# A change to a kernel

A Trainium2 kernel in raw Bass. Each change is traced through the code before it is run; then its result is given, and at the end why.

## The inputs

The reference program's inputs, by name, type and shape:

~~~text
x: float32 [256, 512]
src: int32 [4096]
dst: int32 [4096]
edge_weight: float32 [4096]
L0_gnn_W: float32 [512, 512]
L0_gnn_b: float32 [512]
L0_gnn_diffusion_weights: float32 [4]
L0_ffn_gw1: float32 [512, 256]
L0_ffn_gb1: float32 [256]
L0_ffn_gw2: float32 [256, 8]
L0_ffn_gb2: float32 [8]
L0_ffn_we1: float32 [8, 512, 1024]
L0_ffn_be1: float32 [8, 1024]
L0_ffn_we2: float32 [8, 1024, 512]
L0_ffn_be2: float32 [8, 512]
L1_gnn_weight: float32 [512, 512]
L1_gnn_bias: float32 [512]
L1_ffn_Wr: float32 [8, 512]
L1_ffn_W1: float32 [8, 64, 512]
L1_ffn_W2: float32 [8, 512, 64]
L2_gnn_alpha: float32 [1]
L2_gnn_beta: float32 [1]
L2_gnn_sigma: float32 [1]
L2_ffn_Wg: float32 [512, 16]
L2_ffn_bg: float32 [16]
L2_ffn_We: float32 [16, 512, 512]
L2_ffn_be: float32 [16, 512]
L3_gnn_W: float32 [512, 1024]
L3_gnn_b: float32 [512]
L3_ffn_Wr: float32 [512, 8]
L3_ffn_br: float32 [8]
L3_ffn_W1: float32 [8, 512, 64]
L3_ffn_b1: float32 [8, 64]
L3_ffn_W2: float32 [8, 64, 512]
L3_ffn_b2: float32 [8, 512]
~~~

## The kernel

This version passes the check below. Parts that the changes do not touch are left out, as marked.

~~~python
from contextlib import ExitStack
import concourse.bass as bass
from concourse import mybir
ALU = mybir.AluOpType
ACT = mybir.ActivationFunctionType
F32 = mybir.dt.float32
F32R = mybir.dt.float32r
BF16 = mybir.dt.bfloat16
I32 = mybir.dt.int32
U32 = mybir.dt.uint32
AX_X = mybir.AxisListType.X
P = 128
N = 256
NT = N // P
D = 512
DC = D // P
EDGES = 4096
EC = EDGES // P
EU = 4
HU = 8
EXPERTS = 8
H0 = 1024
HC = H0 // P
PIECES = HC // 2
LN_EPS = 1e-5
NORM_FLOOR = 1e-12
DIFFUSION_STEPS = 3
SMOOTH_STEPS = 10
GATES2 = 16
def build(nc, x, src, dst, edge_weight, L0_gnn_W, L0_gnn_b, L0_gnn_diffusion_weights, L0_ffn_gw1, L0_ffn_gb1,
# ... lines 31 to 34 left out
    with ExitStack() as ctx:
        def sb(name, shape, dt=F32):
            return ctx.enter_context(nc.sbuf_tensor(name, shape, dt))
        sems = {}
        def sig(name):
            if name not in sems:
                sems[name] = ctx.enter_context(nc.semaphore(name))
            return sems[name]
# ... lines 43 to 45 left out
        GIVEN = {
# ... lines 47 to 56 left out
        def at(stage, name, n):
            given = GIVEN[name]
            return sig(name), n + sum(k for s, k in given.items() if every.index(s) < every.index(stage))
        with ExitStack() as outside_experts:
            def early(name, shape):
                return outside_experts.enter_context(nc.sbuf_tensor(name, shape, F32))
            w0 = early("w0", [P, DC, D])
            w1_raw = early("w1_raw", [P, DC, D])
            loopT = early("loopT", [P, NT, N])
            loop = early("loop", [P, NT, N])
            loopTs = early("loopTs", [P, NT, N])
            twoT = early("twoT", [P, NT, N])
        w2_hi = sb("w2_hi", [P, PIECES, D], F32R)
        w2_lo = sb("w2_lo", [P, PIECES, D], F32R)
        hid_hi = sb("hid_hi", [P, HC, P], F32R)
        hid_lo = sb("hid_lo", [P, HC, P], F32R)
        X = sb("X", [P, NT, D])
        xn = sb("xn", [P, NT, D])
        xnT = sb("xnT", [P, DC, N])
        wide = sb("wide", [P, HC, N])
        halves = wide[:].rearrange("p k n -> p (k n)").rearrange("p (h t d) -> p h t d", h=2, t=NT)
        hid0 = wide[:, 0:HC // 2, :].rearrange("p k (h n) -> p (k h) n", n=P)
        spare = halves[:, 0]
        other = halves[:, 1]
        cur = sb("cur", [P, NT, D])
        acc = sb("acc", [P, NT, D])
        supT = sb("supT", [P, DC, N])
        gathT, gathT2 = (other[:, b, :].rearrange("p (c n) -> p c n", c=DC) for b in range(2))
        pickT = acc[:, 0, 0:N].rearrange("p (t n) -> p t n", t=NT)
        pickT2 = acc[:, 1, 0:N].rearrange("p (t n) -> p t n", t=NT)
        put2 = acc[:, 0, N:2 * N]
        y2 = cur[:, 0, :]
        touched = acc[:, 1, N:N + 8]
        put = sb("put", [P, 2, N], F32R)
        be1_now = sb("be1_now", [P, HC])
# ... lines 92 to 97 left out
        ident = sb("ident", [P, P])
        ones = sb("ones", [P, P])
        iota = sb("iota", [P, N], BF16)
# ... lines 101 to 109 left out
        hot_sr = sb("hot_sr", [P, EU, N], F32R)
        hot_dw = sb("hot_dw", [P, EU, 2 * N], F32R)
        cnt = sb("cnt", [P, NT, N])
        adj = sb("adj", [P, NT, N])
        adj_sum = sb("adj_sum", [P, NT])
        adj_inv = sb("adj_inv", [P, NT])
        wgt = sb("wgt", [P, NT, N])
        wgtT = sb("wgtT", [P, NT, N])
        mean_w = sb("mean_w", [P, NT, N])
        deg_inv = sb("deg_inv", [P, N])
        diff_w = sb("diff_w", [P, DIFFUSION_STEPS + 1])
        bias_rows = sb("bias_rows", [70, P])
        bias_cols = sb("bias_cols", [P, 70])
        gb2_b = sb("gb2_b", [P, EXPERTS])
# ... lines 124 to 152 left out
        cwT = sb("cwT", [EXPERTS, N])
        chosen = sb("chosen", [P, NT, EXPERTS], BF16)
        slot = sb("slot", [P, NT, EXPERTS])
        before = sb("before", [P, 4, 4 + EXPERTS])
        plan = sb("plan", [P, 2, EXPERTS], I32)
        off_diag = sb("off_diag", [P, NT, N])
        norm_diag = sb("norm_diag", [P, NT, P])
        cross = supT[:, 0:2, :]
        sim = supT[:, 2:4, :]
        sup = sb("sup", [P, NT, N])
        scaled, scaled2, poly = loop, loopT, twoT
        sc = sb("sc", [P, 16])
        norm = sb("norm", [P, NT])
        r2 = sb("r2", [P, NT])
        rb = sb("rb", [P, NT])
        meanT = sb("meanT", [P, DC])
# ... lines 169 to 184 left out
        PS = ctx.enter_context(nc.psum_tensor("PS", [P, 8, 512], F32))
        WARM = {'F0': 6, 'G0': 8, 'G1a': 8, 'G1b': 4, 'cwT': 5, 'G2a': 12, 'G2b': 12, 'F2a': 6, 'F2b': 10, 'F2c': 5, 'G3': 10}
        TR, OUT, SMALL, HID0, HID = 0, 2, 4, 4, 6
        YB, GB = 6, 7
# ... lines 189 to 191 left out
            def load(to, of, name):
                sp.dma_start(to, of).then_inc(sig(name), 16)
            def load_expert(e, u):
                load(we1_ring[u], L0_ffn_we1[bass.ds(e, 1)].rearrange("a (c p) n -> p (a c) n", p=P), f"ld_we1_slot{u}")
                load(we2_ring[u], L0_ffn_we2[bass.ds(e, 1)].rearrange("a (k p) n -> p (a k) n", p=P), f"ld_we2_slot{u}")
# ... lines 197 to 255 left out
        def _(pool):
            g = nc.gpsimd
            g.iota(iota[:], [[1, N]], base=0, channel_multiplier=0,
                   allow_small_or_imprecise_dtypes=True).then_inc(sig("const_iota"), 1)
            g.memset(ident[:], 0.0).then_inc(sig("pool_fill"), 1)
            g.memset(ones[:], 1.0).then_inc(sig("pool_fill"), 1)
            g.memset(neg_half[:], -0.5).then_inc(sig("pool_fill"), 1)
            pool.wait_ge(sig("pool_fill"), 3)
            g.affine_select(out=ident[:], in_=ident[:], compare_op=ALU.not_equal, fill=1.0, base=0,
                            pattern=[[-1, P]], channel_multiplier=1).then_inc(sig("const_ident"), 1)
            def inverse_std(s):
                for t in range(NT):
                    pool.wait_ge(*at(s, "var", t + 1))
                    g.tensor_scalar(rstd[:, t:t + 1], mv[:, t, 1:2], LN_EPS, None, ALU.add).then_inc(sig("var_eps"), 1)
                    pool.wait_ge(sig("var_eps"), NT * every.index(s) + t + 1)
                    g.tensor_tensor(rstd[:, t:t + 1], rstd[:, t:t + 1], neg_half[:, t:t + 1],
                                    ALU.pow).then_inc(sig("rstd"), 1)
# ... lines 273 to 276 left out
            g.memset(before[:], 0.0).then_inc(sig("const_upto"), 1)
            pool.wait_ge(sig("const_upto"), 1)
            g.affine_select(out=upto[:], in_=ones_b[:], compare_op=ALU.is_ge, fill=0.0, base=0,
                            pattern=[[1, P]], channel_multiplier=-1).then_inc(sig("const_upto"), 1)
            g.memset(spread[:], 1.0).then_inc(sig("const_spread"), 1)
            g.memset(off_diag[:], 1.0).then_inc(sig("const_mask"), 1)
            pool.wait_ge(sig("const_spread"), 1)
            g.affine_select(out=spread[:], in_=spread[:], compare_op=ALU.is_ge, fill=0.0, base=0,
                            pattern=[[1, D]], channel_multiplier=-64).then_inc(sig("const_spread"), 1)
            pool.wait_ge(sig("const_spread"), 2)
            g.affine_select(out=spread[:], in_=spread[:], compare_op=ALU.is_ge, fill=0.0, base=63,
                            pattern=[[-1, D]], channel_multiplier=64).then_inc(sig("const_spread"), 1)
            pool.wait_ge(sig("const_mask"), 1)
            for t in range(NT):
                g.affine_select(out=off_diag[:, t, :], in_=off_diag[:, t, :], compare_op=ALU.not_equal, fill=0.0,
                                base=t * P, pattern=[[-1, N]], channel_multiplier=1).then_inc(sig("const_mask"), 1)
            for s in ("F0", "G1", "F1", "G2"):
                inverse_std(s)
            pool.wait_ge(sig("G2_sumsq"), NT)
            g.tensor_scalar(rs[:], sm[:], NORM_FLOOR, None, ALU.max).then_inc(sig("G2_floored"), 1)
            pool.wait_ge(sig("G2_floored"), 1)
            g.tensor_tensor(rs[:], rs[:], neg_half[:], ALU.pow).then_inc(sig("G2_rnorm"), 1)
            for s in ("F2", "G3", "F3"):
                inverse_std(s)
        @block.vector
        def _(dve):
            v = nc.vector
            own = [0]
            def done(ins):
                own[0] += 1
                ins.then_inc(sig("dve_own"), 1)
                dve.wait_ge(sig("dve_own"), own[0])
            def row_stats(t):
                done(v.bn_stats(bn[:, t, :], X[:, t, :]))
                v.bn_aggr(mv[:, t, :], bn[:, t, :]).then_inc(sig("var"), 1)
            def normalise(s, t):
                dve.wait_ge(*at(s, "rstd", t + 1))
                v.tensor_scalar(xn[:, t, :], X[:, t, :], mv[:, t, 0:1], rstd[:, t:t + 1],
                                ALU.subtract, ALU.mult).then_inc(sig("xn"), 1)
            def norm_tile(s, t):
                row_stats(t)
                normalise(s, t)
# ... lines 319 to 351 left out
            def take_cwT(s, t):
                dve.wait_ge(*at(s, "cwT_ps", t + 1))
                v.tensor_copy(cwT[:, t * P:(t + 1) * P], PS[0:EXPERTS, SMALL + t, 0:P]).then_inc(sig("cwT"), 1)
            def take_support(s):
                dve.wait_ge(*at(s, "supT_ps", 1))
                v.tensor_copy(supT[:, 0:2, :], PS[:, TR, :]).then_inc(sig("supT0"), 1)
# ... lines 358 to 363 left out
            def one_hots(i):
                for u in range(HU):
                    v.tensor_scalar(hot_s8[:, bass.ds(i, 1), u], iota[:], ends8[:, 0, bass.ds(i, 1), u], None,
                                    ALU.is_equal)
                    v.tensor_scalar(hot_d8[:, bass.ds(i, 1), u], iota[:], ends8[:, 1, bass.ds(i, 1), u], None,
                                    ALU.is_equal).then_inc(sig("hot"), 1)
# ... lines 370 to 378 left out
            def take_h(t):
                dve.wait_ge(sig("G0_h"), t + 1)
                v.tensor_tensor(cur[:, t, :], PS[:, OUT + t, :], b0_b[:], ALU.add).then_inc(sig("G0_cur"), 1)
# ... lines 382 to 435 left out
                top2("F0", t, gb2_b, True)
            dve.wait_ge(sig("F0_place"), 1)
            place = PS[:, GB, 0:NT * EXPERTS].rearrange("p (t e) -> p t e", t=NT)
            done(v.tensor_tensor(slot[:], place, chosen[:], ALU.mult))
            v.tensor_scalar(before[:, 0, 4:4 + EXPERTS], PS[:, GB, 2 * EXPERTS:3 * EXPERTS], float(P), None, ALU.is_gt)
            done(v.tensor_scalar(slot[:], slot[:], -1.0, None, ALU.add))
            def pick_tokens(e):
                for t in range(NT):
                    ins = v.tensor_scalar(pickT[:, t, :], iota[:, 0:P], slot[:, t, bass.ds(e, 1)], None, ALU.is_equal)
                ins.then_inc(sig("F0_pickT"), 1)
            pick_tokens(0)
            for t in range(NT):
                take_cwT("F0", t)
            v.tensor_copy(plan[:, 0, :], before[:, 0, 4:4 + EXPERTS])
            done(v.tensor_tensor(before[:, 1, 4:4 + EXPERTS], before[:, 0, 3:3 + EXPERTS],
# ... lines 451 to 461 left out
            def weighted(g):
                for u in range(EU):
                    v.tensor_scalar(hot_sr[:, u, :], iota[:], ends[:, 0, bass.ds(g, 1), u], None, ALU.is_equal)
                    v.tensor_scalar(hot_dw[:, u, 0:N], iota[:], ends[:, 1, bass.ds(g, 1), u],
                                    hi[:, bass.ds(g, 1), u], ALU.is_equal, ALU.mult)
                    v.tensor_scalar(hot_dw[:, u, N:2 * N], iota[:], ends[:, 1, bass.ds(g, 1), u],
                                    lo[:, bass.ds(g, 1), u], ALU.is_equal, ALU.mult).then_inc(sig("hotw"), 1)
            weighted(0)
            dve.wait_ge(sig("F0_plan"), 1)
            def add_block(e):
                for t in range(NT):
                    ins = v.scalar_tensor_tensor(X[:, t, :], in0=PS[:, OUT + t, :], scalar=cw[:, t, bass.ds(e, 1)],
                                                 in1=X[:, t, :], op0=ALU.mult, op1=ALU.add)
                return ins
            def add_expert(e):
                dve.wait_ge(sig("F0_scattered"), e + 1)
                dve.wait_ge(sig("F0_added"), e + 1)
                add_block(e).then_inc(sig("F0_added"), 1)
            def weights_lo(u, k, e):
                dve.wait_ge(sig("F0_w2_hi"), e * HC + (k + 1))
                v.tensor_tensor(w2_lo[:, k % PIECES, :], we2_ring[u][:, k, :], w2_hi[:, k % PIECES, :].bitcast(F32),
                                ALU.subtract).then_inc(sig("F0_w2_lo"), 1)
            def hidden_lo(h, e):
                dve.wait_ge(sig("F0_hid_hi"), e * 2 + (h + 1))
                half = slice(h * HC // 2, (h + 1) * HC // 2)
                v.tensor_tensor(hid_lo[:, half, :], hid0[:, half, :], hid_hi[:, half, :].bitcast(F32),
                                ALU.subtract).then_inc(sig("F0_hid_lo"), 1)
            def expert(g, u, first=False, last=False):
                e = g * 2 + u
                second = dve.value_load(plan[0:1, 0, bass.ds(e, 1)], min_val=0, max_val=1)
                s = dve.value_load(plan[0:1, 1, bass.ds(e, 1)], min_val=0, max_val=EXPERTS)
                if not last:
                    dve.wait_ge(sig("F0_gath_ps"), e * 2 + 2)
                    pick_tokens(e + 1)
                for k in range(PIECES):
                    weights_lo(u, k, e)
                hidden_lo(0, e)
                if not first:
                    add_expert(e - 1)
                else:
                    for t in range(NT):
                        dve.wait_ge(*at("F0", "out", t + 1))
                        ins = v.tensor_tensor(X[:, t, :], PS[:, OUT + t, :], X[:, t, :], ALU.add)
                    ins.then_inc(sig("F0_added"), 1)
                hidden_lo(1, e)
                for k in range(PIECES, HC):
                    weights_lo(u, k, e)
                dve.wait_ge(sig("F0_w2_used"), e * HC + HC)
                dve.wait_ge(sig("F0_y_hi"), e + 1)
                v.tensor_tensor(y_lo[:], PS[:, YB, :], y_hi[:].bitcast(F32), ALU.subtract).then_inc(sig("F0_y_lo"), 1)
                with dve.If(second > 0):
                    for t in range(NT):
                        ins = v.tensor_scalar(pickT2[:, t, :], iota[:, P:2 * P], slot[:, t, bass.ds(e, 1)], None,
                                              ALU.is_equal)
                    ins.then_inc(sig("second_dve"), 1)
                    dve.wait_ge(sig("second_pe"), s * 5 + 5)
                    dve.wait_ge(sig("F0_added"), e + 1)
                    add_block(e).then_inc(sig("second_dve"), 1)
                    dve.wait_ge(sig("second_dve"), s * 2 + 2)
                    v.memset(touched, 0.0)
                if not last:
                    dve.wait_ge(sig("hotw_used"), e * EU + EU)
                    weighted(e + 1)
            expert(0, 0, first=True)
            expert(0, 1)
            with dve.Fori(1, EXPERTS // 2 - 1) as i:
                for u in range(2):
                    expert(i, u)
            for u in range(2):
                expert(EXPERTS // 2 - 1, u, last=u == 1)
            dve.wait_ge(sig("hotw_used"), EC)
            for t in range(NT):
                ins = v.tensor_copy(wgt[:, t, :], PS[:, TR + t, 0:N])
            done(ins)
            for t in range(NT):
                v.tensor_tensor(wgt[:, t, :], PS[:, TR + t, N:2 * N], wgt[:, t, :], ALU.add).then_inc(sig("wgt"), 1)
            add_expert(EXPERTS - 1)
            dve.wait_ge(sig("F0_added"), EXPERTS + 1)
            for t in range(NT):
                norm_tile("G1", t)
            dve.wait_ge(sig("ld_w1g"), 32)
            for t in range(NT):
                ins = v.tensor_tensor(X[:, t, :], X[:, t, :], b1_b[:], ALU.add)
            done(ins)
            take_support("G1")
            dve.wait_ge(sig("deg"), 1)
# ... lines 548 to 552 left out
            for t in range(NT):
                v.tensor_copy(wgtT[:, t, :], PS[:, 7, t * N:(t + 1) * N]).then_inc(sig("wgtT"), 1)
            v.tensor_copy(wr1T[:], PS[:, 6, N:N + DC * EXPERTS]).then_inc(sig("wr1T"), 1)
            for t in range(NT):
                dve.wait_ge(*at("G1", "out", t + 1))
                done(v.tensor_tensor(X[:, t, :], PS[:, OUT + t, :], X[:, t, :], ALU.add))
                norm_tile("F1", t)
# ... lines 560 to 574 left out
            for t in range(NT):
                dve.wait_ge(*at("F1", "out", t + 1))
                done(v.tensor_tensor(X[:, t, :], PS[:, OUT + t, :], X[:, t, :], ALU.add))
                norm_tile("G2", t)
# ... lines 579 to 679 left out
        def _(act):
            a = nc.scalar
            def take_transposed(s, t):
                act.wait_ge(*at(s, "xT", t + 1))
                of = PS[:, TR:TR + 2, :].rearrange("p b (c n) -> p (b c) n", c=2)[:, :, t * P:(t + 1) * P]
                a.activation(xnT[:, :, t * P:(t + 1) * P], of, ACT.Copy).then_inc(sig("xnT"), 1)
            def router_exp(s, t, softmax_of_two=False):
                act.wait_ge(*at(s, "neg_m", t + 1))
                a.activation(ex[:, t, 0:EXPERTS], lg[:, t, 0:EXPERTS], ACT.Exp, bias=neg_m[:, t:t + 1],
                             accum_out=sm[:, t:t + 1]).then_inc(sig("exp"), 1)
                if softmax_of_two:
                    act.wait_ge(sig("F0_gap"), t + 1)
                    a.activation(gap[:, t:t + 1], gap[:, t:t + 1], ACT.Exp).then_inc(sig("F0_gap_exp"), 1)
            def take_support(s):
                act.wait_ge(*at(s, "supT_ps", 2))
                a.activation(supT[:, 2:4, :], PS[:, TR + 1, :], ACT.Copy).then_inc(sig("supT1"), 1)
            def activate(s, t, func, bias):
                act.wait_ge(*at(s, "hidden", t + 1))
                if bias:
                    for k in range(DC):
                        ins = a.activation(wide[:, t * DC + k, 0:P], PS[:, HID + t, k * P:(k + 1) * P], func,
                                           bias=bias_cols[:, 66 + k:67 + k])
                else:
                    ins = a.activation(wide[:, t * DC:(t + 1) * DC, 0:P],
                                       PS[:, HID + t, :].rearrange("p (k n) -> p k n", k=DC), func)
                ins.then_inc(sig("act"), 1)
            for t in range(NT):
                take_transposed("G0", t)
            def gate(t):
                act.wait_ge(sig("F0_gate"), t + 1)
                for j in range(NT):
                    a.activation(wide[:, j, t * P:(t + 1) * P], PS[:, 6, (t * NT + j) * P:(t * NT + j + 1) * P], ACT.Relu,
                                 bias=bias_cols[:, 64 + j:65 + j]).then_inc(sig("F0_gate_act"), 1)
            for c in range(DC):
                act.wait_ge(sig("wT_ps"), c + 1)
                a.activation(w1T[:, c, :], PS[:, 4 + c, :], ACT.Copy).then_inc(sig("w1T"), 1)
            take_transposed("F0", 0)
            act.wait_ge(sig("bias_cols"), 1)
            gate(0)
            take_transposed("F0", 1)
            router_exp("F0", 0, True)
            gate(1)
            router_exp("F0", 1, True)
            for c in range(DC):
                act.wait_ge(sig("wT_ps"), DC + c + 1)
                a.activation(w2T[:, c, :], PS[:, c, :], ACT.Copy).then_inc(sig("w2T"), 1)
            be1_cols = bias_cols[:, 0:EXPERTS * HC].rearrange("p (g u k) -> p g u k", u=2, k=HC)
            plans = plan[:].rearrange("p a (g u) -> p a g u", u=2)
            gb = PS[:, GB, :].rearrange("p (c n) -> p c n", c=DC)
            def take_gathered(e, u):
                act.wait_ge(sig("F0_gath_ps"), e * 2 + 1)
                a.activation(put[:, u, :], PS[:, YB, 0:N], ACT.Copy).then_inc(sig("F0_gath"), 1)
                act.wait_ge(sig("F0_gath_ps"), e * 2 + 2)
                a.activation(gathT, gb, ACT.Copy).then_inc(sig("F0_gath"), 1)
            def weights_hi(g, u, k, first=False):
                if not first:
                    act.wait_ge(sig("F0_w2_used"), (g * 2 + u) * HC + (k - PIECES + 1))
                a.activation(w2_hi[:, k % PIECES, :], we2_ring[u][:, k, :], ACT.Copy).then_inc(sig("F0_w2_hi"), 1)
            def expert(g, u, first=False, last=False):
                e = g * 2 + u
                second = act.value_load(plans[0:1, 0, bass.ds(g, 1), u], min_val=0, max_val=1)
                s = act.value_load(plans[0:1, 1, bass.ds(g, 1), u], min_val=0, max_val=EXPERTS)
                def gelu(k, bias, name):
                    a.activation(hid0[:, k, :], PS[:, HID0 + k // 4, (k % 4) * P:(k % 4 + 1) * P], ACT.Gelu,
                                 bias=bias).then_inc(sig(name), 1)
                act.wait_ge(sig(f"ld_we2_slot{u}"), g * 16 + 16)
                for k in range(PIECES):
                    weights_hi(g, u, k, first)
                for k in range(HC):
                    if k % 4 == 0:
                        act.wait_ge(sig("F0_hidden"), e * 2 + (k // 4 + 1))
                    gelu(k, be1_cols[:, bass.ds(g, 1), u, k], "F0_act")
                    if k % 4 == 3:
                        act.wait_ge(sig("F0_act"), e * HC + (k + 1))
                        half = slice(k - 3, k + 1)
                        a.activation(hid_hi[:, half, :], hid0[:, half, :], ACT.Copy).then_inc(sig("F0_hid_hi"), 1)
                if not last:
                    take_gathered(e + 1, (u + 1) % 2)
                for k in range(PIECES, HC):
                    weights_hi(g, u, k)
                act.wait_ge(sig("F0_w2_used"), e * HC + HC)
                a.activation(y_hi[:], PS[:, YB, :], ACT.Copy).then_inc(sig("F0_y_hi"), 1)
                with act.If(second > 0):
                    a.activation(be1_now[:], be1_cols[:, bass.ds(g, 1), u, :], ACT.Copy).then_inc(sig("second_act"), 1)
                    act.wait_ge(sig("second_pe"), s * 5 + 1)
                    a.activation(put2, PS[:, HID0, 0:N], ACT.Copy)
                    a.activation(gathT2, gb, ACT.Copy).then_inc(sig("second_act"), 1)
                    act.wait_ge(sig("second_act"), s * (HC + 3) + 1)
                    for k in range(HC):
                        if k % 4 == 0:
                            act.wait_ge(sig("second_pe"), s * 5 + (k // 4 + 2))
                        gelu(k, be1_now[:, k:k + 1], "second_act")
                    act.wait_ge(sig("second_pe"), s * 5 + 4)
                    a.activation(y2, PS[:, YB, :], ACT.Copy).then_inc(sig("second_act"), 1)
            take_gathered(0, 0)
            act.wait_ge(sig("F0_plan"), 1)
            expert(0, 0, first=True)
            expert(0, 1)
            with act.Fori(1, EXPERTS // 2 - 1) as i:
                for u in range(2):
                    expert(i, u)
# ... lines 781 to 794 left out
            for t in range(NT):
                act.wait_ge(sig("G2_masked"), t + 1)
                a.activation(sup[:, t, :], sim[:, t, :], ACT.Exp, scale=sc[:, 3:4]).then_inc(sig("G2_simexp"), 1)
            def take_w3T(k):
                act.wait_ge(sig("w3T_ps"), k + 1)
                a.activation(w3T[:, k, :], PS[:, 4 + k % 4, :], ACT.Copy).then_inc(sig("w3T"), 1)
            for k in range(4):
                take_w3T(k)
# ... lines 803 to 819 left out
        def _(pe):
            mm = nc.tensor.matmul
            turn = nc.tensor.transpose
            def transposes(s, t):
                pe.wait_ge(*at(s, "xn", t + 1))
                if t:
                    pe.wait_ge(*at(s, "xnT", t))
                for c in range(DC):
                    ins = turn(PS[:, TR + c // 2, (c % 2) * N + t * P:(c % 2) * N + (t + 1) * P],
                               xn[:, t, c * P:(c + 1) * P], ident[:])
                ins.then_inc(sig("xT"), 1)
            def xnT_ready(s, t):
                pe.wait_ge(*at(s, "xnT", t + 1))
            def project(t, lhsT, w, name="out", more=False, first=True):
                for c in range(DC):
                    ins = mm(PS[:, OUT + t, :], lhsT(c, t), w[:, c, :], start=first and c == 0,
                             stop=not more and c == DC - 1)
                if not more:
                    ins.then_inc(sig(name), 1)
            def of_xnT(c, t):
                return xnT[:, c, t * P:(t + 1) * P]
            def of_supT(c, t):
                return supT[:, c, t * P:(t + 1) * P]
            def of_wide(c, t):
                return wide[:, t * DC + c, 0:P]
            def logits(t, lhsT, w, chunks):
                for c in range(chunks):
                    ins = mm(PS[:, SMALL + t, 0:EXPERTS], lhsT(c, t), w[:, c, :], start=c == 0, stop=c == chunks - 1)
                ins.then_inc(sig("logits"), 1)
            def transpose_cw(s, t):
                pe.wait_ge(*at(s, "cw", t + 1))
                turn(PS[0:EXPERTS, SMALL + t, 0:P], cw[:, t, :], ident[:]).then_inc(sig("cwT_ps"), 1)
            def aggregate(m):
                for c in range(DC):
                    for t in range(NT):
                        ins = mm(PS[:, TR + c // 2, (c % 2) * N:(c % 2 + 1) * N], xn[:, t, c * P:(c + 1) * P], m[:, t, :],
                                 start=t == 0, stop=t == NT - 1)
                    if c % 2 == 1:
                        ins.then_inc(sig("supT_ps"), 1)
            def graph_step(lhsT, z, bank, name, ready):
                for t in range(NT):
                    for k in range(NT):
                        if t == 0:
                            ready(k)
                        ins = mm(PS[:, bank + t, :], lhsT[:, k, t * P:(t + 1) * P], z[:, k, :],
                                 start=k == 0, stop=k == NT - 1)
                    ins.then_inc(sig(name), 1)
            def keep_warm(n, bank):
                for _ in range(n):
                    mm(PS[:, bank, 0:P], ones[:], ones[:], start=True, stop=True)
# ... lines 870 to 873 left out
            def count_edges(g, first=False, last=False):
                for u in range(HU):
                    pe.wait_ge(sig("hot"), g * HU + (u + 1))
                    for t in range(NT):
                        ins = mm(PS[:, 4 + t, 0:N],
                                 hot_s8[:, bass.ds(g, 1), u, t * P:(t + 1) * P].rearrange("p a n -> p (a n)"),
                                 hot_d8[:, bass.ds(g, 1), u].rearrange("p a n -> p (a n)"),
                                 start=first and u == 0, stop=last and u == HU - 1)
                return ins
            def project_h(t):
                xnT_ready("G0", t)
                pe.wait_ge(sig("ld_w0"), 16)
                project(t, of_xnT, w0, "G0_h")
# ... lines 887 to 944 left out
                mm(cols, ones_b[:], chosen[:, 0, :], start=True, stop=False)
                ins = mm(cols, (upto, ones_b)[k][:], chosen[:, 1, :], start=False, stop=True)
            ins.then_inc(sig("F0_place"), 1)
            for t in range(NT):
                transpose_cw("F0", t)
            plans = plan[:].rearrange("p a (g u) -> p a g u", u=2)
            def gather(picks):
                for c in range(DC):
                    for t in range(NT):
                        ins = mm(PS[:, GB, c * P:(c + 1) * P], xn[:, t, c * P:(c + 1) * P], picks[:, t, :],
                                 start=t == 0, stop=t == NT - 1)
                return ins
            def turn_picks(bank, picks):
                for t in range(NT):
                    ins = turn(PS[:, bank, t * P:(t + 1) * P], picks[:, t, :], ident[:])
                return ins
            def gather_expert(e):
                pe.wait_ge(sig("F0_pickT"), e + 1)
                turn_picks(YB, pickT).then_inc(sig("F0_gath_ps"), 1)
                gather(pickT).then_inc(sig("F0_gath_ps"), 1)
            def hidden_units(u, tokens, name):
                for k in range(HC):
                    for c in range(DC):
                        ins = mm(PS[:, HID0 + k // 4, (k % 4) * P:(k % 4 + 1) * P],
                                 we1_ring[u][:, c, k * P:(k + 1) * P], tokens[:, c, :], start=c == 0, stop=c == DC - 1)
                    if k % 4 == 3:
                        ins.then_inc(sig(name), 1)
            def scatter(e, u):
                pe.wait_ge(sig("F0_y_hi"), e + 1)
                pe.wait_ge(sig("F0_y_lo"), e + 1)
                pe.wait_ge(sig("F0_added"), e + 1)
                for t in range(NT):
                    for part, of in enumerate((y_hi, y_lo)):
                        ins = mm(PS[:, OUT + t, :], put[:, u, t * P:(t + 1) * P], of[:], start=part == 0, stop=part == 1)
                ins.then_inc(sig("F0_scattered"), 1)
            def expert(g, u, first=False, last=False):
                e = g * 2 + u
                second = pe.value_load(plans[0:1, 0, bass.ds(g, 1), u], min_val=0, max_val=1)
                s = pe.value_load(plans[0:1, 1, bass.ds(g, 1), u], min_val=0, max_val=EXPERTS)
                pe.wait_ge(sig(f"ld_we1_slot{u}"), g * 16 + 16)
                pe.wait_ge(sig("F0_gath"), e * 2 + 2)
                if first:
                    pe.wait_ge(*at("F0", "cwT", NT))
                    pe.wait_ge(sig("w2T"), DC)
                hidden_units(u, gathT, "F0_hidden")
                if not first:
                    pe.wait_ge(sig("hotw"), e * EU + 1)
                    scatter(e - 1, (u + 1) % 2)
                else:
                    pe.wait_ge(sig("ld_be2"), 16)
                    for t in range(NT):
                        mm(PS[:, OUT + t, :], cwT[:, t * P:(t + 1) * P], be2_sb[:], start=True,
                           stop=True).then_inc(sig("out"), 1)
                if not last:
                    gather_expert(e + 1)
                    pe.wait_ge(sig("F0_gath"), e * 2 + 3)
                for k in range(HC):
                    if k % 4 == 0:
                        pe.wait_ge(sig("F0_hid_hi"), e * 2 + (k // 4 + 1))
                    pe.wait_ge(sig("F0_w2_hi"), e * HC + (k + 1))
                    mm(PS[:, YB, :], hid_hi[:, k, :], w2_hi[:, k % PIECES, :], start=k == 0, stop=False)
                    pe.wait_ge(sig("F0_w2_lo"), e * HC + (k + 1))
                    mm(PS[:, YB, :], hid_hi[:, k, :], w2_lo[:, k % PIECES, :], start=False, stop=False)
                    if k % 4 == 0:
                        pe.wait_ge(sig("F0_hid_lo"), e * 2 + (k // 4 + 1))
                    mm(PS[:, YB, :], hid_lo[:, k, :], w2_hi[:, k % PIECES, :], start=False,
                       stop=k == HC - 1).then_inc(sig("F0_w2_used"), 1)
                with pe.If(second > 0):
                    keep_warm(WARM['F0'], HID0)
                    pe.wait_ge(sig("second_dve"), s * 2 + 1)
                    if not last:
                        pe.wait_ge(sig("F0_gath"), e * 2 + 4)
                    turn_picks(HID0, pickT2)
                    gather(pickT2).then_inc(sig("second_pe"), 1)
                    pe.wait_ge(sig("second_act"), s * (HC + 3) + 2)
                    hidden_units(u, gathT2, "second_pe")
                    pe.wait_ge(sig("F0_y_hi"), e + 1)
                    pe.wait_ge(sig("F0_y_lo"), e + 1)
                    for k in range(HC):
                        pe.wait_ge(sig("second_act"), s * (HC + 3) + (k + 3))
                        ins = mm(PS[:, YB, :], hid0[:, k, :], we2_ring[u][:, k, :], start=k == 0, stop=k == HC - 1)
                    ins.then_inc(sig("second_pe"), 1)
                    pe.wait_ge(sig("second_act"), s * (HC + 3) + (HC + 3))
                    pe.wait_ge(sig("F0_added"), e + 1)
                    for t in range(NT):
                        ins = mm(PS[:, OUT + t, :], put2[:, t * P:(t + 1) * P], y2, start=True, stop=True)
                    ins.then_inc(sig("second_pe"), 1)
                for j in range(EU):
                    pe.wait_ge(sig("hotw"), e * EU + (j + 1))
                    for t in range(NT):
                        ins = mm(PS[:, TR + t, :], hot_sr[:, j, t * P:(t + 1) * P], hot_dw[:, j, :],
                                 start=first and j == 0, stop=last and j == EU - 1)
                    ins.then_inc(sig("hotw_used"), 1)
            gather_expert(0)
            pe.wait_ge(sig("F0_plan"), 1)
            expert(0, 0, first=True)
            expert(0, 1)
            with pe.Fori(1, EXPERTS // 2 - 1) as i:
                for u in range(2):
                    expert(i, u)
            for u in range(2):
                expert(EXPERTS // 2 - 1, u, last=u == 1)
            pe.wait_ge(sig("ld_wr1"), 16)
            pe.wait_ge(sig("F0_y_hi"), EXPERTS)
            pe.wait_ge(sig("F0_y_lo"), EXPERTS)
            for c in range(DC):
                turn(PS[:, 6, N + c * EXPERTS:N + (c + 1) * EXPERTS], wr_rows[:, c * P:(c + 1) * P],
                     ident[0:EXPERTS, 0:EXPERTS])
            for t in range(NT):
                ins = mm(PS[:, 6, 0:N], ones[:], cnt[:, t, :], start=t == 0, stop=t == NT - 1)
            ins.then_inc(sig("deg"), 1)
            pe.wait_ge(sig("wgt"), NT)
            scatter(EXPERTS - 1, 1)
            keep_warm(WARM['G1a'], 4)
            for t in range(NT):
                for k in range(NT):
                    ins = turn(PS[:, 7, t * N + k * P:t * N + (k + 1) * P], wgt[:, k, t * P:(t + 1) * P], ident[:])
            ins.then_inc(sig("wgtT_ps"), 1)
            pe.wait_ge(*at("G1", "xn", 1))
            keep_warm(WARM['G1b'], 4)
            pe.wait_ge(*at("G1", "xn", NT))
            aggregate(wgt)
            pe.wait_ge(*at("G1", "supT0", 1))
            pe.wait_ge(*at("G1", "supT1", 1))
            pe.wait_ge(sig("ld_w1g"), 32)
            for t in range(NT):
                project(t, of_supT, w1g)
            def small_experts(s, wr, w1, w2, b2):
                def hidden(t):
                    for k in range(DC):
                        for c in range(DC):
                            ins = mm(PS[:, HID + t, k * P:(k + 1) * P], w1[:, c, k * P:(k + 1) * P], of_xnT(c, t),
                                     start=c == 0, stop=c == DC - 1)
                    ins.then_inc(sig("hidden"), 1)
                def spread_weights(t):
                    pe.wait_ge(*at(s, "cwT", t + 1))
                    for k in range(DC):
                        ins = mm(PS[:, TR + t, k * P:(k + 1) * P], spread[:, k * P:(k + 1) * P],
                                 cwT[:, t * P:(t + 1) * P], start=True, stop=True)
                    ins.then_inc(sig("spread"), 1)
# ... lines 1085 to 1117 left out
            def transpose_w3(k):
                for c in range(DC):
                    ins = turn(PS[:, 4 + k % 4, c * P:(c + 1) * P], w3_raw[:, c, k * P:(k + 1) * P], ident[:])
                ins.then_inc(sig("w3T_ps"), 1)
# ... lines 1122 to 1185 left out
_INS = ['x', 'src', 'dst', 'edge_weight', 'L0_gnn_W', 'L0_gnn_b', 'L0_gnn_diffusion_weights', 'L0_ffn_gw1',
# ... lines 1187 to 1190 left out
def kernel(**inputs):
# ... lines 1192 to 1197 left out
    for name in _INS:
        a = _np.ascontiguousarray(inputs[name])
        arrays[f"in_{name}_dram"] = a
        args.append(nc.dram_tensor(f"in_{name}_dram", a.shape, _mybir.dt.from_np(a.dtype), kind="ExternalInput").ap())
    args.append(nc.dram_tensor("out_dram", (N, D), F32, kind="ExternalOutput").ap())
# ... lines 1203 to 1206 left out
~~~

## The check

Each version is built for the chip and then run in the instruction-level simulator with its race detector on. The run must end, and the outputs must be finite and agree with the reference within bounds. A version can fail by a data race, a semaphore race, a deadlock, NaN or inf, wrong values, a read of memory that it has not written, or a refusal by the build. The simulator fills memory that was never written with NaN and refuses most reads of bytes that still belong to an earlier tile.

## Change 1, to the kernel above

~~~diff
--- before.py
+++ after.py
@@ -66,10 +66,15 @@
             loop = early("loop", [P, NT, N])
             loopTs = early("loopTs", [P, NT, N])
             twoT = early("twoT", [P, NT, N])
+            supT = early("supT", [P, DC, N])
+            wgtT = early("wgtT", [P, NT, N])
+            sup = early("sup", [P, NT, N])
         w2_hi = sb("w2_hi", [P, PIECES, D], F32R)
         w2_lo = sb("w2_lo", [P, PIECES, D], F32R)
         hid_hi = sb("hid_hi", [P, HC, P], F32R)
         hid_lo = sb("hid_lo", [P, HC, P], F32R)
+        xn_hi = sb("xn_hi", [P, NT, D], F32R)
+        xn_lo = sb("xn_lo", [P, NT, D], F32R)
         X = sb("X", [P, NT, D])
         xn = sb("xn", [P, NT, D])
         xnT = sb("xnT", [P, DC, N])
@@ -80,9 +85,9 @@
         other = halves[:, 1]
         cur = sb("cur", [P, NT, D])
         acc = sb("acc", [P, NT, D])
-        supT = sb("supT", [P, DC, N])
-        gathT, gathT2 = (other[:, b, :].rearrange("p (c n) -> p c n", c=DC) for b in range(2))
-        pickT = acc[:, 0, 0:N].rearrange("p (t n) -> p t n", t=NT)
+        gathT = other.rearrange("p t (c u n) -> p (t c) u n", c=2, u=2)
+        gathT2 = cur[:, 1, :].rearrange("p (c n) -> p c n", c=DC)
+        pickT = sb("pickT", [P, NT, 2, P], F32R)
         pickT2 = acc[:, 1, 0:N].rearrange("p (t n) -> p t n", t=NT)
         put2 = acc[:, 0, N:2 * N]
         y2 = cur[:, 0, :]
@@ -114,7 +119,6 @@
         adj_sum = sb("adj_sum", [P, NT])
         adj_inv = sb("adj_inv", [P, NT])
         wgt = sb("wgt", [P, NT, N])
-        wgtT = sb("wgtT", [P, NT, N])
         mean_w = sb("mean_w", [P, NT, N])
         deg_inv = sb("deg_inv", [P, N])
         diff_w = sb("diff_w", [P, DIFFUSION_STEPS + 1])
@@ -159,7 +163,6 @@
         norm_diag = sb("norm_diag", [P, NT, P])
         cross = supT[:, 0:2, :]
         sim = supT[:, 2:4, :]
-        sup = sb("sup", [P, NT, N])
         scaled, scaled2, poly = loop, loopT, twoT
         sc = sb("sc", [P, 16])
         norm = sb("norm", [P, NT])
@@ -290,7 +293,12 @@
             for t in range(NT):
                 g.affine_select(out=off_diag[:, t, :], in_=off_diag[:, t, :], compare_op=ALU.not_equal, fill=0.0,
                                 base=t * P, pattern=[[-1, N]], channel_multiplier=1).then_inc(sig("const_mask"), 1)
-            for s in ("F0", "G1", "F1", "G2"):
+            inverse_std("F0")
+            pool.wait_ge(sig("F0_parts"), NT)
+            for t in range(NT):
+                g.tensor_tensor(xn_lo[:, t, :], xn[:, t, :], xn_hi[:, t, :].bitcast(F32),
+                                ALU.subtract).then_inc(sig("F0_parts"), 1)
+            for s in ("G1", "F1", "G2"):
                 inverse_std(s)
             pool.wait_ge(sig("G2_sumsq"), NT)
             g.tensor_scalar(rs[:], sm[:], NORM_FLOOR, None, ALU.max).then_inc(sig("G2_floored"), 1)
@@ -439,9 +447,12 @@
             done(v.tensor_tensor(slot[:], place, chosen[:], ALU.mult))
             v.tensor_scalar(before[:, 0, 4:4 + EXPERTS], PS[:, GB, 2 * EXPERTS:3 * EXPERTS], float(P), None, ALU.is_gt)
             done(v.tensor_scalar(slot[:], slot[:], -1.0, None, ALU.add))
-            def pick_tokens(e):
-                for t in range(NT):
-                    ins = v.tensor_scalar(pickT[:, t, :], iota[:, 0:P], slot[:, t, bass.ds(e, 1)], None, ALU.is_equal)
+            slots = slot[:].rearrange("p t (g u) -> p t g u", u=2)
+            def pick_tokens(g):
+                for t in range(NT):
+                    for u in range(2):
+                        ins = v.tensor_scalar(pickT[:, t, u, :], iota[:, 0:P], slots[:, t, bass.ds(g, 1), u], None,
+                                              ALU.is_equal)
                 ins.then_inc(sig("F0_pickT"), 1)
             pick_tokens(0)
             for t in range(NT):
@@ -490,9 +501,9 @@
                 e = g * 2 + u
                 second = dve.value_load(plan[0:1, 0, bass.ds(e, 1)], min_val=0, max_val=1)
                 s = dve.value_load(plan[0:1, 1, bass.ds(e, 1)], min_val=0, max_val=EXPERTS)
-                if not last:
-                    dve.wait_ge(sig("F0_gath_ps"), e * 2 + 2)
-                    pick_tokens(e + 1)
+                if u == 1 and not last:
+                    dve.wait_ge(sig("F0_turned"), e + 1)
+                    pick_tokens(g + 1)
                 for k in range(PIECES):
                     weights_lo(u, k, e)
                 hidden_lo(0, e)
@@ -529,16 +540,19 @@
                     expert(i, u)
             for u in range(2):
                 expert(EXPERTS // 2 - 1, u, last=u == 1)
+            v.memset(touched, 0.0).then_inc(sig("F0_over"), 1)
+            add_expert(EXPERTS - 1)
+            dve.wait_ge(sig("F0_added"), EXPERTS + 1)
+            for t in range(NT):
+                row_stats(t)
             dve.wait_ge(sig("hotw_used"), EC)
             for t in range(NT):
                 ins = v.tensor_copy(wgt[:, t, :], PS[:, TR + t, 0:N])
             done(ins)
+            normalise("G1", 0)
             for t in range(NT):
                 v.tensor_tensor(wgt[:, t, :], PS[:, TR + t, N:2 * N], wgt[:, t, :], ALU.add).then_inc(sig("wgt"), 1)
-            add_expert(EXPERTS - 1)
-            dve.wait_ge(sig("F0_added"), EXPERTS + 1)
-            for t in range(NT):
-                norm_tile("G1", t)
+            normalise("G1", 1)
             dve.wait_ge(sig("ld_w1g"), 32)
             for t in range(NT):
                 ins = v.tensor_tensor(X[:, t, :], X[:, t, :], b1_b[:], ALU.add)
@@ -705,6 +719,9 @@
                 ins.then_inc(sig("act"), 1)
             for t in range(NT):
                 take_transposed("G0", t)
+            def split_xn(t):
+                act.wait_ge(*at("F0", "xn", t + 1))
+                a.activation(xn_hi[:, t, :], xn[:, t, :], ACT.Copy).then_inc(sig("F0_parts"), 1)
             def gate(t):
                 act.wait_ge(sig("F0_gate"), t + 1)
                 for j in range(NT):
@@ -718,6 +735,8 @@
             gate(0)
             take_transposed("F0", 1)
             router_exp("F0", 0, True)
+            split_xn(0)
+            split_xn(1)
             gate(1)
             router_exp("F0", 1, True)
             for c in range(DC):
@@ -725,12 +744,14 @@
                 a.activation(w2T[:, c, :], PS[:, c, :], ACT.Copy).then_inc(sig("w2T"), 1)
             be1_cols = bias_cols[:, 0:EXPERTS * HC].rearrange("p (g u k) -> p g u k", u=2, k=HC)
             plans = plan[:].rearrange("p a (g u) -> p a g u", u=2)
-            gb = PS[:, GB, :].rearrange("p (c n) -> p c n", c=DC)
-            def take_gathered(e, u):
-                act.wait_ge(sig("F0_gath_ps"), e * 2 + 1)
-                a.activation(put[:, u, :], PS[:, YB, 0:N], ACT.Copy).then_inc(sig("F0_gath"), 1)
-                act.wait_ge(sig("F0_gath_ps"), e * 2 + 2)
-                a.activation(gathT, gb, ACT.Copy).then_inc(sig("F0_gath"), 1)
+            def take_gathered(g):
+                for h in range(2):
+                    act.wait_ge(sig("F0_gath_ps"), g * 2 + (h + 1))
+                    a.activation(gathT[:, 2 * h:2 * h + 2], PS[:, (GB, HID0)[h], :].rearrange("p (c u n) -> p c u n", c=2, u=2),
+                                 ACT.Copy).then_inc(sig("F0_gath"), 1)
+            def take_put(e, u):
+                act.wait_ge(sig("F0_turned"), e + 1)
+                a.activation(put[:, u, :], PS[:, YB, 0:N], ACT.Copy).then_inc(sig("F0_put"), 1)
             def weights_hi(g, u, k, first=False):
                 if not first:
                     act.wait_ge(sig("F0_w2_used"), (g * 2 + u) * HC + (k - PIECES + 1))
@@ -753,8 +774,10 @@
                         act.wait_ge(sig("F0_act"), e * HC + (k + 1))
                         half = slice(k - 3, k + 1)
                         a.activation(hid_hi[:, half, :], hid0[:, half, :], ACT.Copy).then_inc(sig("F0_hid_hi"), 1)
+                if u == 1 and not last:
+                    take_gathered(g + 1)
                 if not last:
-                    take_gathered(e + 1, (u + 1) % 2)
+                    take_put(e + 1, (u + 1) % 2)
                 for k in range(PIECES, HC):
                     weights_hi(g, u, k)
                 act.wait_ge(sig("F0_w2_used"), e * HC + HC)
@@ -763,7 +786,7 @@
                     a.activation(be1_now[:], be1_cols[:, bass.ds(g, 1), u, :], ACT.Copy).then_inc(sig("second_act"), 1)
                     act.wait_ge(sig("second_pe"), s * 5 + 1)
                     a.activation(put2, PS[:, HID0, 0:N], ACT.Copy)
-                    a.activation(gathT2, gb, ACT.Copy).then_inc(sig("second_act"), 1)
+                    a.activation(gathT2, PS[:, GB, :].rearrange("p (c n) -> p c n", c=DC), ACT.Copy).then_inc(sig("second_act"), 1)
                     act.wait_ge(sig("second_act"), s * (HC + 3) + 1)
                     for k in range(HC):
                         if k % 4 == 0:
@@ -771,7 +794,8 @@
                         gelu(k, be1_now[:, k:k + 1], "second_act")
                     act.wait_ge(sig("second_pe"), s * 5 + 4)
                     a.activation(y2, PS[:, YB, :], ACT.Copy).then_inc(sig("second_act"), 1)
-            take_gathered(0, 0)
+            take_gathered(0)
+            take_put(0, 0)
             act.wait_ge(sig("F0_plan"), 1)
             expert(0, 0, first=True)
             expert(0, 1)
@@ -948,20 +972,18 @@
             for t in range(NT):
                 transpose_cw("F0", t)
             plans = plan[:].rearrange("p a (g u) -> p a g u", u=2)
-            def gather(picks):
+            def gather_pair(g):
+                pe.wait_ge(sig("F0_pickT"), g + 1)
                 for c in range(DC):
-                    for t in range(NT):
-                        ins = mm(PS[:, GB, c * P:(c + 1) * P], xn[:, t, c * P:(c + 1) * P], picks[:, t, :],
-                                 start=t == 0, stop=t == NT - 1)
+                    for k, (part, t) in enumerate((part, t) for part in (xn_hi, xn_lo) for t in range(NT)):
+                        ins = mm(PS[:, (GB, HID0)[c // 2], (c % 2) * 2 * P:(c % 2 + 1) * 2 * P],
+                                 part[:, t, c * P:(c + 1) * P], pickT[:, t, :, :], start=k == 0, stop=k == 2 * NT - 1)
+                    if c % 2 == 1:
+                        ins.then_inc(sig("F0_gath_ps"), 1)
+            def turn_picks(bank, u):
+                for t in range(NT):
+                    ins = turn(PS[:, bank, t * P:(t + 1) * P], pickT[:, t, u, :].bitcast(F32), ident[:])
                 return ins
-            def turn_picks(bank, picks):
-                for t in range(NT):
-                    ins = turn(PS[:, bank, t * P:(t + 1) * P], picks[:, t, :], ident[:])
-                return ins
-            def gather_expert(e):
-                pe.wait_ge(sig("F0_pickT"), e + 1)
-                turn_picks(YB, pickT).then_inc(sig("F0_gath_ps"), 1)
-                gather(pickT).then_inc(sig("F0_gath_ps"), 1)
             def hidden_units(u, tokens, name):
                 for k in range(HC):
                     for c in range(DC):
@@ -970,6 +992,7 @@
                     if k % 4 == 3:
                         ins.then_inc(sig(name), 1)
             def scatter(e, u):
+                pe.wait_ge(sig("F0_put"), e + 1)
                 pe.wait_ge(sig("F0_y_hi"), e + 1)
                 pe.wait_ge(sig("F0_y_lo"), e + 1)
                 pe.wait_ge(sig("F0_added"), e + 1)
@@ -979,14 +1002,22 @@
                 ins.then_inc(sig("F0_scattered"), 1)
             def expert(g, u, first=False, last=False):
                 e = g * 2 + u
+                def edges(j0, j1):
+                    for j in range(j0, j1):
+                        pe.wait_ge(sig("hotw"), e * EU + (j + 1))
+                        for t in range(NT):
+                            ins = mm(PS[:, TR + t, :], hot_sr[:, j, t * P:(t + 1) * P], hot_dw[:, j, :],
+                                     start=first and j == 0, stop=last and j == EU - 1)
+                        ins.then_inc(sig("hotw_used"), 1)
                 second = pe.value_load(plans[0:1, 0, bass.ds(g, 1), u], min_val=0, max_val=1)
                 s = pe.value_load(plans[0:1, 1, bass.ds(g, 1), u], min_val=0, max_val=EXPERTS)
                 pe.wait_ge(sig(f"ld_we1_slot{u}"), g * 16 + 16)
-                pe.wait_ge(sig("F0_gath"), e * 2 + 2)
+                if u == 0:
+                    pe.wait_ge(sig("F0_gath"), g * 2 + 2)
                 if first:
-                    pe.wait_ge(*at("F0", "cwT", NT))
                     pe.wait_ge(sig("w2T"), DC)
-                hidden_units(u, gathT, "F0_hidden")
+                    pe.wait_ge(sig("F0_put"), 1)
+                hidden_units(u, gathT[:, :, u, :], "F0_hidden")
                 if not first:
                     pe.wait_ge(sig("hotw"), e * EU + 1)
                     scatter(e - 1, (u + 1) % 2)
@@ -995,9 +1026,13 @@
                     for t in range(NT):
                         mm(PS[:, OUT + t, :], cwT[:, t * P:(t + 1) * P], be2_sb[:], start=True,
                            stop=True).then_inc(sig("out"), 1)
+                edges(0, EU // 2)
+                if u == 1 and not last:
+                    pe.wait_ge(sig("F0_act"), e * HC + HC // 2)
+                    gather_pair(g + 1)
                 if not last:
-                    gather_expert(e + 1)
-                    pe.wait_ge(sig("F0_gath"), e * 2 + 3)
+                    turn_picks(YB, (u + 1) % 2).then_inc(sig("F0_turned"), 1)
+                    pe.wait_ge(sig("F0_put"), e + 2)
                 for k in range(HC):
                     if k % 4 == 0:
                         pe.wait_ge(sig("F0_hid_hi"), e * 2 + (k // 4 + 1))
@@ -1010,12 +1045,16 @@
                     mm(PS[:, YB, :], hid_lo[:, k, :], w2_hi[:, k % PIECES, :], start=False,
                        stop=k == HC - 1).then_inc(sig("F0_w2_used"), 1)
                 with pe.If(second > 0):
-                    keep_warm(WARM['F0'], HID0)
                     pe.wait_ge(sig("second_dve"), s * 2 + 1)
                     if not last:
-                        pe.wait_ge(sig("F0_gath"), e * 2 + 4)
-                    turn_picks(HID0, pickT2)
-                    gather(pickT2).then_inc(sig("second_pe"), 1)
+                        pe.wait_ge(sig("F0_gath"), g * 2 + (2, 4)[u])
+                    for t in range(NT):
+                        turn(PS[:, HID0, t * P:(t + 1) * P], pickT2[:, t, :], ident[:])
+                    for c in range(DC):
+                        for t in range(NT):
+                            ins = mm(PS[:, GB, c * P:(c + 1) * P], xn[:, t, c * P:(c + 1) * P], pickT2[:, t, :],
+                                     start=t == 0, stop=t == NT - 1)
+                    ins.then_inc(sig("second_pe"), 1)
                     pe.wait_ge(sig("second_act"), s * (HC + 3) + 2)
                     hidden_units(u, gathT2, "second_pe")
                     pe.wait_ge(sig("F0_y_hi"), e + 1)
@@ -1029,13 +1068,11 @@
                     for t in range(NT):
                         ins = mm(PS[:, OUT + t, :], put2[:, t * P:(t + 1) * P], y2, start=True, stop=True)
                     ins.then_inc(sig("second_pe"), 1)
-                for j in range(EU):
-                    pe.wait_ge(sig("hotw"), e * EU + (j + 1))
-                    for t in range(NT):
-                        ins = mm(PS[:, TR + t, :], hot_sr[:, j, t * P:(t + 1) * P], hot_dw[:, j, :],
-                                 start=first and j == 0, stop=last and j == EU - 1)
-                    ins.then_inc(sig("hotw_used"), 1)
-            gather_expert(0)
+                edges(EU // 2, EU)
+            pe.wait_ge(*at("F0", "cwT", NT))
+            pe.wait_ge(sig("F0_parts"), 2 * NT)
+            gather_pair(0)
+            turn_picks(YB, 0).then_inc(sig("F0_turned"), 1)
             pe.wait_ge(sig("F0_plan"), 1)
             expert(0, 0, first=True)
             expert(0, 1)
@@ -1044,18 +1081,17 @@
                     expert(i, u)
             for u in range(2):
                 expert(EXPERTS // 2 - 1, u, last=u == 1)
+            pe.wait_ge(sig("F0_over"), 1)
+            scatter(EXPERTS - 1, 1)
             pe.wait_ge(sig("ld_wr1"), 16)
-            pe.wait_ge(sig("F0_y_hi"), EXPERTS)
-            pe.wait_ge(sig("F0_y_lo"), EXPERTS)
             for c in range(DC):
                 turn(PS[:, 6, N + c * EXPERTS:N + (c + 1) * EXPERTS], wr_rows[:, c * P:(c + 1) * P],
                      ident[0:EXPERTS, 0:EXPERTS])
             for t in range(NT):
                 ins = mm(PS[:, 6, 0:N], ones[:], cnt[:, t, :], start=t == 0, stop=t == NT - 1)
             ins.then_inc(sig("deg"), 1)
+            keep_warm(WARM['G1a'], 4)
             pe.wait_ge(sig("wgt"), NT)
-            scatter(EXPERTS - 1, 1)
-            keep_warm(WARM['G1a'], 4)
             for t in range(NT):
                 for k in range(NT):
                     ins = turn(PS[:, 7, t * N + k * P:t * N + (k + 1) * P], wgt[:, k, t * P:(t + 1) * P], ident[:])
~~~

### Trace

1. The hunks, in order.
- SBUF: supT, wgtT and sup become early buffers. xn_hi and xn_lo (F32R) join the overlay. gathT becomes [P,4,2,128] over all of `other`, gathT2 moves to cur[:,1], and pickT becomes its own F32R [P,2,2,128].
- Pool: waits F0_parts NT, then writes xn_lo.
- DVE: pick_tokens works by pair and waits F0_turned. The tail adds F0_over and reorders G1 statistics, wgt and normalise.
- ACT: split_xn; take_gathered(g) from banks 7 and 4; take_put from bank 6; gathT2 from bank 7.
- PE: gather_pair, turn_picks(bank, u), a put wait in scatter, edges split in two, waits moved, keep_warm dropped in the If, and the last scatter moved forward.

2. Overlay bytes per partition. Early: w0 8K, w1_raw 8K, four 2K buffers (24K), then supT 24–28K, wgtT 28–30K, sup 30–32K. Over them: w2_hi 8K, w2_lo 8K, hid_hi 4K, hid_lo 4K (24K), xn_hi 24–28K, xn_lo 28–32K. X still starts clear of early bytes, at 32K. The new aliases are supT/xn_hi and wgtT+sup/xn_lo. Does either side overlap in time? The last xn_hi/xn_lo read is gather_pair(3), in expert 5. supT is written after supT_ps from G1's `aggregate`. wgtT is copied from bank 7, which PE transposes after every expert; the wait just before that copy is in left-out lines. sup is written in G2. Before F0, no printed line writes these three. Net growth is pickT's 2 KiB; the full total cannot be formed.

3. xn parts. ACT's split_xn(t) waits F0 xn t+1; take_transposed("F0",1) already needed both tiles, so no cycle appears. F0_parts: ACT brings 2, Pool waits 2 and brings 4, PE waits 4. Pool's increments come only after its own wait, so only ACT's can meet the value 2. Pool reads xn and xn_hi in SBUF and writes SBUF, so PSUM is not involved. F32R output is also how DVE makes w2_lo; on Pool's rounding of F32R the Trainium skill does not say. xn is next overwritten in G1, after the whole PE chain.

4. pickT. pick_tokens(0) gives F0_pickT 1. In expert e=1 (g=0,u=1), DVE waits F0_turned 2. PE makes 1 before the loop and 2 in expert 0, after turning slot 1. Thus both slots of pair 0 and gather_pair(0) are finished before overwriting. F0_pickT 2 then frees gather_pair(1), which waits g+1=2. Middle: e=3 waits F0_turned 4, made by expert 2. Last pair: e=5 waits 6, picks pair 3, gather_pair(3) waits 4. e=7 is last and skips. Indices stay at or below 3.

5. Gather PSUM. Chunks c=0,1 go to bank 7 columns 0:256 and 256:512, c=2,3 to bank 4 likewise. Each c finishes its four matmuls before the next start clears bits, so no partial sum is lost. xn_hi·pick + xn_lo·pick gives the full sum. The moving operand is [P,2,128], contiguous, against a 256-column output: 256 elements each. ACT's view (c,u,n) matches that order and goes to gathT[:,2h:2h+2]; hidden_units reads gathT[:,c,u,:].

6. Is bank 4 free at gather_pair(0)? take_cwT reads banks 4 and 5 on DVE after pick_tokens(0). The line `pe.wait_ge(*at("F0", "cwT", NT))` now stands before the gather, and closes it. The DVE read of `place` in bank 7 precedes F0_pickT 1. At e=1, bank 4 holds hidden units 0–3; PE waits F0_act 8+4=12, so those four gelus are done. ACT still reads bank 5 for 4–7, another bank. At e=5 the value is 44, the same relation. Bank 7's earlier readers finished under F0_gath or second_act.

7. gathT writes. In e=1 ACT waits F0_gath_ps 3 and 4, incremented by gather_pair(1) after hidden_units(1) had read gathT. PE matmuls complete in program order, so that increment covers these reads. Expert 2 waits F0_gath g*2+2=4. The u=1 expert needs no new wait: its slot came with the pair. Its bank 4 and 5 are free because expert 0's y matmuls waited F0_hid_hi 2, after all its gelus.

8. Bank 6 and put. Initial F0_turned 1, take_put(0) gives F0_put 1, and PE waits it in the first expert. Expert e turns to e+2, ACT's take_put(e+1) waits e+2, PE waits F0_put e+2 before writing YB. Before turning, scatter(e-1) waited y_hi and y_lo e, so bank 6 has been read; the second pass's y2 read is under second_act HC+3. put slot (u+1)%2 was read by scatter(e-1) before that turn. Final F0_put is 8, and scatter(7) asks 8.

9. Does the split of edges deadlock or race? Expert 0: weighted(0) gives hotw 4; edges(0,2) ask 1, 2. Banks 0 and 1 were freed by `pe.wait_ge(sig("w2T"), DC)`. hotw_used reaches 2 before the y matmuls, 4 at the end, and DVE waits 4 before overwriting. Expert 7 ends at 32. SP's ring waits are left out; whether one uses an intermediate hotw_used, or an old F0_gath count, cannot be told.

10. The second pass. For u=0 PE waits F0_gath g*2+2, for u=1 g*2+4, or nothing when last. That protects banks 7 and 4 while ACT takes the next pair. gathT2 in cur[:,1] is disjoint from y2 in cur[:,0]. ACT writes it after second_pe s*5+1; PE reads it after second_act +2. ACT and PE meet no cycle: take_gathered and take_put come before ACT's y_hi, and PE supplied both earlier.

11. Tail. Could scatter(7) overwrite OUT while DVE's second add_block reads it? Removing the earlier wgt wait removes that cover, but DVE waits second_dve s*2+2 before leaving the If, then raises F0_over, which PE waits. scatter's F0_added 8 is met by the first addition and add_expert 0–6. DVE raises F0_over before waiting F0_scattered 8, so no cycle. If expert 7 has a second pass, two memsets of touched follow each other on DVE, with no wait between them.

12. row_stats follows F0_added 9. Both var increments feed Pool per tile; mv and bn are indexed by t. normalise("G1",0) follows the done wgt copy; PE's aggregate waits xn NT and wgt NT, after DVE's reads of banks 0 and 1. The turns into bank 6 follow y_hi and y_lo 8, now inside scatter. keep_warm in bank 4 has no live reader.

13. No printed line leads to a failure. The riskiest new access is the gather's use of bank 4, closed by the cwT wait at first and by `pe.wait_ge(sig("F0_act"), e * HC + HC // 2)` afterwards. The remainder is the unprinted SP waits, the SBUF total and builder rules on the F32R operands. The forecast is a pass.

Verdict before the run: it passes the check (chance of passing: 82 in 100).

### Result

The version passed the check.

## Why change 1 passed

A near version failed with a data race:

~~~text
PsumBankConflict: PSUM bank conflict (core 0): PE WRITE(PS) and the earlier Activation READ(PS) both use PSUM bank 6, partitions 0-31, and nothing orders them: the earlier instruction is Activation instruction #25 and engine PE is only synchronized with Activation instructions through #24.
Prior Instruction I-1791 : ACT Activation wait:S[F0_turned]>=1 out=[dt.float32r@put_set:[[512, 128], [1, 256]]] in=[dt.float32@PS_set+3072:[[4096, 128], [1, 256]], 0, 1, 0] func=ActivationFunctionType.Copy  update:S[F0_put]++1
[cut]
~~~

From that version to this one:

~~~diff
--- before.py
+++ after.py
@@ -1017,4 +1017,5 @@
                 if first:
                     pe.wait_ge(sig("w2T"), DC)
+                    pe.wait_ge(sig("F0_put"), 1)
                 hidden_units(u, gathT[:, :, u, :], "F0_hidden")
                 if not first:
~~~

The easiest place to break is bank 6 (`YB`) in the first expert. The change moves ACT's copy of the turned picks out of `take_gathered` into `take_put`, which reads `PS[:, YB, 0:N]` and raises `F0_put` instead of `F0_gath`. Formerly `pe.wait_ge(sig("F0_gath"), e * 2 + 2)` covered both copies. Now the `F0_gath` wait covers only the two `gathT` copies. `take_put(0, 0)` comes after them on ACT.

Before an expert after the first writes bank 6 again with `turn_picks(YB, (u + 1) % 2)`, the expert before it has already waited for that put copy at `pe.wait_ge(sig("F0_put"), e + 2)`; the `F0_put` wait in `scatter` asks for one less. The first expert has no expert before it. Its later wait for `F0_put` 2 stands after that write, so only `pe.wait_ge(sig("F0_put"), 1)` orders the read of bank 6 before it.

The near version lacks just that line. Its message names ACT's Copy into `put_set` with `S[F0_put]++1` as instruction #25, and PE as synchronized through #24, likely the second `gathT` copy. The PE write is not identified in the part shown; it is likely `turn_picks(YB, 1)` in expert 0. The rule comes from the message, and the Trainium skill's PSUM page also requires accesses by two engines to one bank and quadrant to be kept apart.

The trace in hindsight. Step 8 decided it: it follows `F0_turned` 1 to `F0_put` 1, notes that PE waits for it in the first expert, and covers later experts through the wait for `F0_put` e+2 and the `y_hi` and `y_lo` waits in `scatter`. It does not name the write that this wait protects, `turn_picks(YB, 1)`, and step 13 ranks bank 4 as riskier, while the near version's run shows the failure at bank 6. The recounted values hold: `F0_act` 12 and 44, `F0_added` 8, `F0_put` 8, `hotw_used` 32. The pass settles, for this check, the doubts of steps 2, 3 and 9 about the SBUF total, Pool's F32R output and the unprinted SP waits, all of which rested on left-out lines or unstated rules. Behaviour on a chip is not run.

To carry over. When a copy out of a PSUM bank gets its own semaphore instead of a shared one, check every later write to that bank for a wait on the new semaphore, above all in a first trip, which has no earlier trip whose wait covers the copy.
